# A change to a kernel

A Trainium2 kernel in raw Bass. Each change is traced through the code before it is run; then its result is given, and at the end why.

## The inputs

The reference program's inputs, by name, type and shape:

~~~text
L0_attn_x: float32 [4, 1024, 128]
L0_attn_Wqkv: float32 [128, 384]
L0_attn_Wo: float32 [128, 128]
L0_attn_conv_w: float32 [128, 7]
L0_ffn_gate_W: float32 [128, 8]
L0_ffn_W1: float32 [8, 128, 64]
L0_ffn_b1: float32 [8, 64]
L0_ffn_W2: float32 [8, 64, 128]
L0_ffn_b2: float32 [8, 128]
L0_ffn_Ws1: float32 [128, 64]
L0_ffn_bs1: float32 [64]
L0_ffn_Ws2: float32 [64, 128]
L0_ffn_bs2: float32 [128]
L0_ffn_route_scale: float32 []
~~~

## The kernel

This version passes the check below. Parts that the changes do not touch are left out, as marked.

~~~python
from contextlib import ExitStack
import numpy as np
import concourse.bass as bass
from concourse import mybir
F32 = mybir.dt.float32
BF16 = mybir.dt.bfloat16
ALU = mybir.AluOpType
ACT = mybir.ActivationFunctionType
AX_X = mybir.AxisListType.X
P = 128
HEADS = 8
HD = P // HEADS
# ... lines 13 to 15 left out
T = 1024
NT = T // P
HALF = 512
TPH = HALF // P
# ... lines 20 to 33 left out
TERM_BUFS = 4
WARM_UP = 28
FILL_SUM = 12
FILL_FRONT = 5
CH = 5
N_DMA = 16
# ... lines 40 to 42 left out
PSA_V_TOK, PSA_FK_TOK, PSA_SCORES, PSA_SCORES_T, PSA_X, PSA_K, PSA_Q, PSA_V = range(8)
# ... lines 44 to 47 left out
N_SUMS, N_SIDE = 4, 2
N_CONV_STEPS = TAPS
N_FRONT = 3
# ... lines 51 to 55 left out
def upto(b, per_batch, n):
    return b * per_batch + n
# ... lines 58 to 61 left out
def freed(b, use, half):
    return upto(b, N_PSA_FREE, PSA_AHEAD + 2 * (use - (use > PSA_SCORES_T)) + half + 1)
class Chain:
    def __init__(self, sem, per_batch):
        self.sem, self.per_batch = sem, per_batch
    def start(self, eng, b):
        self.eng, self.b, self.n = eng, b, 0
    def __call__(self, ins):
        self.n += 1
        ins.then_inc(self.sem, 1)
        self.eng.wait_ge(self.sem, upto(self.b, self.per_batch, self.n))
    def done(self):
        assert self.n == self.per_batch, (self.n, self.per_batch)
def block_kernel(nc, x, Wqkv, Wo, conv_w, gate_W, W1, b1, W2, b2, Ws1, bs1, Ws2, bs2, route_scale, out):
    B = x.shape[0]
    x_tok = x.rearrange("b (j p) c -> b p j c", p=P)
    out_tok = out.rearrange("b (j p) c -> b p j c", p=P)
    with ExitStack() as ctx:
        def sb(name, shape, dt=F32):
            return ctx.enter_context(nc.sbuf_tensor(name, shape, dt))
        def psum(name, shape, dt=F32):
            return ctx.enter_context(nc.psum_tensor(name, shape, dt))
        def sem(name):
            return ctx.enter_context(nc.semaphore(name))
        ctx.enter_context(nc.allow_non_contiguous_dma(reason="small bias vectors"))
        ident = sb("ident", [P, P])
# ... lines 88 to 97 left out
        wqkv = sb("wqkv", [P, 3 * P])
        wo = sb("wo", [P, P])
# ... lines 100 to 103 left out
        bs1c = sb("bs1c", [P, 1])
        rscale = sb("rscale", [P, 1])
        row_mean = sb("row_mean", [P, 1 + CH])
# ... lines 107 to 114 stand in the diff
        v_tok = sb("v_tok", [P, NT, P])
        bn = sb("bn", [P, NT, 6])
        mv = sb("mv", [P, NT, 2])
        neg_mean = sb("neg_mean", [P, 3, NT])
        var1, rstd1, nmr1 = sb("var1", [P, NT]), sb("rstd1", [P, NT]), sb("nmr1", [P, NT])
        ss2, var2, rstd2 = sb("ss2", [P, NT]), sb("var2", [P, NT]), sb("rstd2", [P, NT])
        ss3, var3, rstd3, nmr3 = sb("ss3", [P, NT]), sb("var3", [P, NT]), sb("rstd3", [P, NT]), sb("nmr3", [P, NT])
        ss4, var4, rstd4 = sb("ss4", [P, NT]), sb("var4", [P, NT]), sb("rstd4", [P, NT])
        squares, squares4 = sb("squares", [P, NT, P]), sb("squares4", [P, TPH, P])
        top = sb("top", [P, NT, HEADS])
        prob = sb("prob", [P, NT, NM, HEADS])
        den = sb("den", [P, NT, HEADS])
# ... lines 127 to 133 stand in the diff
        kexp, fkT = sb("kexp", [P, T]), sb("fkT", [P, T])
        qexp, fqT = sb("qexp", [P, T]), sb("fqT", [P, T])
        ksum = sb("ksum", [P, 1])
# ... lines 137 to 143 stand in the diff
        low_terms = space[:, n_terms:n_terms + T].rearrange("p (j c) -> p j c", c=P)
        hT = space[:, n_terms + T:n_terms + 2 * T]
        scoresT = space[:, 7 * T:8 * T]
        assert n_terms + 2 * T <= 8 * T
        x3T = sb("x3T", [P, T])
        gate_shared = sb("gate_shared", [P, T])
# ... lines 150 to 153 left out
        gT = sb("gT", [24, 2, HALF], BF16)
        hid = sb("hid", [P, CH, T])
        y_out = sb("y_out", [P, NT, P])
        psA = psum("psA", [P, 2, HALF])
        psG = psum("psG", [P, 2, HALF])
        psH = psum("psH", [P, HALF])
        psY = psum("psY", [P, HALF])
        psF = psum("psF", [P, 2, HALF])
        wqkv_ld, conv_ld, wo_ld, ffn_ld = sem("wqkv_ld"), sem("conv_ld"), sem("wo_ld"), sem("ffn_ld")
        x_in_ld, x_res_ld, out_stored = sem("x_in_ld"), sem("x_res_ld"), [sem(f"out_stored{h}") for h in range(2)]
        pool_set, zeros_set, consts_ready = sem("pool_set"), sem("zeros_set"), sem("consts_ready")
        ident_ready = sem("ident_ready")
        w_zeroed, w_means, w_centred = sem("w_zeroed"), sem("w_means"), sem("w_centred")
        stats1 = sem("stats1")
        bn_done = sem("bn_done")
        first_step, first_var = sem("first_step"), sem("first_var")
# ... lines 170 to 176 stand in the diff
        kv_summed, kv_ready = sem("kv_summed"), sem("kv_ready")
        prod_ready, group_summed = sem("prod_ready"), sem("group_summed")
        logit_ready, prob_ready, softmax_step = sem("logit_ready"), sem("prob_ready"), sem("softmax_step")
        v_shifted, low_ready, low_used = sem("v_shifted"), sem("low_ready"), sem("low_used")
# ... lines 181 to 187 stand in the diff
        gates_turned, shared_ready = sem("gates_turned"), sem("shared_ready")
        gate_spread, gated = sem("gate_spread"), sem("gated")
        gate_step, gT_ready, experts_summed = sem("gate_step"), sem("gT_ready"), sem("experts_summed")
        ss4_ready, out_scaled = sem("ss4_ready"), sem("out_scaled")
        out_ready = [sem(f"out_ready{h}") for h in range(2)]
        softmax_chain = Chain(softmax_step, N_SOFTMAX_STEPS)
        first_chain = Chain(first_step, N_FIRST_STEPS)
        conv_chain = Chain(conv_step, N_CONV_STEPS)
# ... lines 196 to 202 stand in the diff
            return eng.tensor_tensor(prods[:, QUADS * (s % 2) + q, t0:T], qT[:, t0:T],
                                     kT[:, PRE - off + t0:PRE - off + T], ALU.mult)
# ... lines 205 to 211 stand in the diff
            return N_HIDDEN * (u - (2 * B - 2)) + c
        def hidden_bank(u, c):
# ... lines 214 to 219 stand in the diff
            return psY[:] if u == 2 * B - 1 else psA[:, u % 2, :]
        def output_tile(u, n):
            return (psH if u == 2 * B - 1 and n >= TPH // 2 else outputs(u))[:, bass.ts(n, P)]
        def end_parts(u):
            return [range(0, TPH // 2), range(TPH // 2, TPH)] if u == 2 * B - 1 else [range(TPH)]
        def turned_gates(u):
            return (psG[0:24, 1, :] if u < 2 * B - 1 else psH[0:24, :]).bitcast(BF16)[:, 0:HALF]
        block = ctx.enter_context(nc.Block())
        @block.sync
        def _(sp):
            sp.dma_start(x_in[:], x_tok[0]).then_inc(x_in_ld, 16)
            sp.dma_start(wqkv[:], Wqkv).then_inc(wqkv_ld, 16)
            sp.dma_start(cw[:], conv_w).then_inc(conv_ld, 16)
            sp.dma_start(wo[:], Wo).then_inc(wo_ld, 16)
# ... lines 234 to 240 left out
            for part in range(3):
                sp.dma_start(w2[8 * part:8 * part + 8, 4, :], b2).then_inc(ffn_ld, 16)
# ... lines 243 to 247 left out
            def load_next(b):
                sp.wait_ge(xn_ready, upto(b, NT, NT))
                sp.dma_start(x_in[:], x_tok[b + 1]).then_inc(x_in_ld, 16)
            def load_residual(b):
                sp.wait_ge(x2_ready, upto(b, NT, 0))
                sp.dma_start(x_res[:], x_tok[b]).then_inc(x_res_ld, 16)
            def shift_v(b):
                sp.wait_ge(psA_free, freed(b, PSA_V_TOK, 1))
# ... lines 256 to 261 left out
            def store(u):
                for part in end_parts(u):
                    sp.wait_ge(out_ready[u % 2], upto(u // 2, TPH, part[-1] + 1))
                    tiles = slice(u % 2 * TPH + part[0], u % 2 * TPH + part[-1] + 1)
                    sp.dma_start(out_tok[u // 2][:, tiles], y_out[:, tiles]).then_inc(out_stored[u % 2], 16)
# ... lines 267 to 278 left out
            for half in range(2):
                sp.wait_ge(out_stored[half], upto(B, N_DMA, half * N_DMA))
        N_FFN_LD = 16 * 12
        @block.gpsimd
        def _(pool):
# ... lines 284 to 309 left out
            def more_constants():
# ... lines 311 to 321 left out
                for part in range(3):
# ... lines 323 to 326 left out
                    pool.wait_ge(pool_set, 4 + part)
                nc.gpsimd.memset(neg_half[0:1, 0:1], -0.5).then_inc(consts_ready, 1)
            def rstd_of(var, src, scale, rstd, step, value, cols):
                nc.gpsimd.tensor_scalar(var[:, cols], src, scale, EPS, ALU.mult, ALU.add).then_inc(step, 1)
# ... lines 331 to 338 left out
            def ln1(b):
# ... lines 340 to 343 left out
                rstd_of(var1, mv[:, :, 1], 1.0, rstd1, ln1_step, upto(b - 1, 2, 1), slice(0, NT)).then_inc(ln1_step, 1)
                pool.wait_ge(ln1_step, upto(b - 1, 2, 2))
                nc.gpsimd.tensor_tensor(nmr1[:], neg_mean[:, b % 3, :], rstd1[:], ALU.mult).then_inc(ln1_ready, 1)
            def add_tap(b, into, tap, added):
                nc.gpsimd.dma_start(tap_home(b, into), tap_home(b, tap), accum_op=ALU.add).then_inc(added, N_DMA)
# ... lines 349 to 352 left out
            def sum_taps_second(b):
                pool.wait_ge(tap_scaled, upto(b - 1, TAPS, 6))
                pool.wait_ge(sums_added, N_DMA * upto(b - 1, N_SUMS, 1))
                add_tap(b, 0, 4, sums_added)
                pool.wait_ge(side_added, N_DMA * upto(b - 1, N_SIDE, 1))
                add_tap(b, 2, 5, side_added)
            def sum_taps_third(b):
                pool.wait_ge(tap_scaled, upto(b - 1, TAPS, 7))
                pool.wait_ge(sums_added, N_DMA * upto(b - 1, N_SUMS, 2))
                add_tap(b, 0, 6, sums_added)
                pool.wait_ge(sums_added, N_DMA * upto(b - 1, N_SUMS, 3))
                pool.wait_ge(side_added, N_DMA * upto(b - 1, N_SIDE, 2))
                add_tap(b, 0, 2, sums_added)
            def ln2(u):
                pool.wait_ge(ss2_ready, u + 1)
                cols = slice(u % 2 * TPH, (u % 2 + 1) * TPH)
                rstd_of(var2, ss2[:, cols], 1.0 / P, rstd2, ln2_step, u + 1, cols).then_inc(ln2_ready, 1)
# ... lines 370 to 383 left out
            def add_residual(u):
                tiles = slice(0, TPH)
                pool.wait_ge(out_scaled, u // 2 + 1)
                nc.gpsimd.tensor_tensor(y_out[:, tiles, :], y_out[:, tiles, :], x2[:, tiles, :],
                                        ALU.add).then_inc(out_ready[0], TPH)
# ... lines 389 to 421 left out
        def _(act):
            def copy(dst, src):
                return nc.scalar.activation(dst, src, ACT.Copy)
            def evacuate(b, use, half, dst):
                act.wait_ge(psA_full, filled(b, use, half))
                copy(dst, psA[:, half, :]).then_inc(psA_free, 1)
# ... lines 428 to 447 stand in the diff
            def evacuate_q(b):
                for half in range(2):
                    evacuate(b - 1, PSA_Q, half, qT[:, bass.ts(half, HALF)])
            def evacuate_v(b):
                for half in range(2):
                    evacuate(b - 1, PSA_V, half, vT[:, VPRE + half * HALF:VPRE + (half + 1) * HALF])
            def scale_taps(b, taps):
                for tap in taps:
                    if tap == 0:
                        act.wait_ge(psA_free, freed(b - 1, PSA_V, 1))
# ... lines 458 to 460 left out
                        else:
                            act.wait_ge(hT_ready, upto(b - 1, 2, 0))
                    elif tap == 4:
                        act.wait_ge(fk_ready, upto(b, 1, 1))
                    elif tap == 5:
                        act.wait_ge(fq_ready, upto(b, 1, 1))
                    elif tap == 6:
                        act.wait_ge(sums_added, N_DMA * upto(b - 1, N_SUMS, 1))
                    nc.scalar.activation(tap_home(b, tap), vT[:, VPRE - tap:VPRE - tap + T], ACT.Copy,
                                         scale=cw[:, TAPS - 1 - tap:TAPS - tap]).then_inc(tap_scaled, 1)
            def features(b):
                act.wait_ge(psA_free, freed(b - 1, PSA_Q, 1))
                if b >= 2:
                    act.wait_ge(sums_added, N_DMA * upto(b - 1, N_SUMS, 0))
                nc.scalar.activation(kexp[:], kT[:, PRE:PRE + T], ACT.Exp)
                nc.scalar.activation(fkT[:], kT[:, PRE:PRE + T], ACT.Relu).then_inc(k_feat, 1)
                nc.scalar.activation(qexp[:], qT[:], ACT.Exp)
                act.wait_ge(low_used, b)
                nc.scalar.activation(fqT[:], qT[:], ACT.Relu).then_inc(q_feat, 1)
            def token_major_v(b):
                act.wait_ge(terms_ready, upto(b, NT, 0))
                for half in range(2):
                    evacuate(b, PSA_V_TOK, half, v_tok[:, half * TPH:(half + 1) * TPH, :].rearrange("p j c -> p (j c)"))
            def token_major_fk(b):
                for half in range(2):
                    evacuate(b, PSA_FK_TOK, half, fk_tok[:, half * TPH:(half + 1) * TPH, :].rearrange("p j c -> p (j c)"))
            def scores(b):
                for half in range(2):
                    evacuate(b, PSA_SCORES, half, scoresT[:, bass.ts(half, HALF)])
# ... lines 490 to 492 left out
            def unit_tiles(u):
                return range(u % 2 * TPH, (u % 2 + 1) * TPH)
# ... lines 495 to 503 stand in the diff
                    act.wait_ge(x2_ready, upto(u, TPH, n + 1))
                    last = nc.scalar.activation(squares[:, j, :], x2_of(u)[:, j, :], ACT.Square,
                                                bias=neg_mean[:, u // 2 % 3, j:j + 1], accum_out=ss3[:, j:j + 1])
                last.then_inc(ss3_ready, 1)
            def normalise3(u):
                act.wait_ge(ln3_ready, u + 1)
                for j in unit_tiles(u):
                    last = nc.scalar.activation(xn3[:, j, :], x2_of(u)[:, j, :], ACT.Identity, bias=nmr3[:, j:j + 1],
                                                scale=rstd3[:, j:j + 1])
                last.then_inc(xn3_ready, 1)
            def evacuate_x3(u):
                act.wait_ge(front_full, upto(u, N_FRONT, 1))
                copy(x3T[:, half_cols(u)], front(u, X3)).then_inc(front_free, 1)
            def gate_logits(u):
                act.wait_ge(front_full, upto(u, N_FRONT, 2))
                copy(gate_shared[:, half_cols(u)], front(u, C4)).then_inc(front_free, 1)
                act.wait_ge(front_full, upto(u, N_FRONT, 3))
                if u:
                    act.wait_ge(gate_step, upto(u - 1, N_GATE_STEPS, 1))
                nc.scalar.activation(gexp[:], front(u, LOGITS)[:, 0:TPH * EXPERTS].rearrange("p (j e) -> p j e", e=EXPERTS),
                                     ACT.Exp, scale=-1.0).then_inc(front_free, 1)
# ... lines 525 to 534 left out
            def gates_expert_major(u):
                act.wait_ge(gates_turned, u + 1)
                copy(gT[:, u % 2, :], turned_gates(u)).then_inc(gT_ready, 1)
            def gate_rows(u):
                act.wait_ge(gT_ready, u + 1)
                copy(hid[0:24, 4, half_cols(u)], gT[:, u % 2, :]).then_inc(shared_ready, 1)
            def norm4(u):
# ... lines 542 to 544 left out
                for i, part in enumerate(end_parts(u)):
                    act.wait_ge(experts_summed, u + 1 + i)
                    for n in part:
                        j = unit_tiles(u)[n]
                        last = nc.scalar.activation(kept[:, n, :], output_tile(u, n), ACT.Square,
                                                    accum_out=ss4[:, j:j + 1])
                    last.then_inc(ss4_ready, 1)
            def scale_outputs(u):
                if u >= 2:
                    act.wait_ge(out_stored[0], upto(u // 2, N_DMA, 0))
                act.wait_ge(ln4_ready, u + 1)
                for j in range(TPH):
                    last = nc.scalar.activation(y_out[:, j, :], outputs(u)[:, bass.ts(j, P)], ACT.Copy,
                                                scale=rstd4[:, j:j + 1])
                last.then_inc(out_scaled, 1)
            normalise1(0)
            act.wait_ge(psA_free, freed(-1, PSA_X, 1))
# ... lines 562 to 565 left out
            for b in range(B + 1):
                attn, ffn, more = b < B, b >= 1, b < B - 1
                u0, u1 = 2 * b - 2, 2 * b - 1
                if attn:
                    if b == 0:
                        token_major_v(b)
                    if b == 0:
                        token_major_fk(b)
                    if ffn:
# ... lines 575 to 581 stand in the diff
                        norm3_squares(u1)
                        hidden(u0, range(0, 2))
                    if more and b:
# ... lines 585 to 653 left out
        def _(dve):
# ... lines 655 to 659 left out
            def first_norm():
                dve.wait_ge(x_in_ld, N_DMA)
                first_chain.start(dve, 0)
                for half in range(2):
                    tiles = range(half * TPH, (half + 1) * TPH)
                    cols = slice(half * TPH, (half + 1) * TPH)
                    for j in tiles:
                        last = nc.vector.bn_stats(bn[:, j, :], x_in[:, j, :])
                    first_chain(last)
                    for j in tiles:
                        last = nc.vector.bn_aggr(mv[:, j, :], bn[:, j, :])
                    first_chain(last)
                    nc.vector.tensor_scalar(var1[:, cols], mv[:, cols, 1], EPS, None, ALU.add).then_inc(first_var, 1)
                for half in range(2):
                    cols = slice(half * TPH, (half + 1) * TPH)
                    dve.wait_ge(first_rstd, half + 1)
                    nc.vector.scalar_tensor_tensor(out=nmr1[:, cols], in0=mv[:, cols, 0], scalar=-1.0,
                                                   in1=rstd1[:, cols], op0=ALU.mult,
                                                   op1=ALU.mult).then_inc(first_normed, 1)
# ... lines 679 to 685 stand in the diff
                    last = nc.vector.bn_stats(bn[:, j, :], x_in[:, j, :])
                last.then_inc(bn_done, 1)
                dve.wait_ge(bn_done, upto(b - 1, 1, 1))
                for j in range(NT):
                    last = nc.vector.bn_aggr(mv[:, j, :], bn[:, j, :])
                last.then_inc(stats1, 1)
            def centre_weights():
                dve.wait_ge(consts_ready, 1)
                nc.vector.tensor_copy(identb[:], ident[:])
                dve.wait_ge(wo_ld, 16)
                nc.vector.tensor_reduce(row_mean[:, 0:1], wo[:], AX_X, ALU.add)
                dve.wait_ge(ffn_ld, N_FFN_LD)
                nc.vector.tensor_reduce(row_mean[:, 1:1 + CH], w2[:], AX_X, ALU.add).then_inc(w_means, 1)
# ... lines 699 to 701 left out
                nc.vector.tensor_scalar(wo[:], wo[:], row_mean[:, 0:1], None, ALU.subtract)
                nc.vector.tensor_tensor(w2[:], w2[:], row_mean[:, 1:1 + CH].unsqueeze(2).to_broadcast([P, CH, P]),
                                        ALU.subtract).then_inc(w_centred, 1)
            def key_features(b):
                dve.wait_ge(k_feat, upto(b, 1, 1))
                nc.vector.scalar_tensor_tensor(out=fkT[:], in0=kexp[:], scalar=1.0, in1=fkT[:], op0=ALU.min,
                                               op1=ALU.add, accum_out=ksum[:]).then_inc(fk_ready, 1)
            def query_features(b):
                dve.wait_ge(q_feat, upto(b, 1, 1))
                nc.vector.scalar_tensor_tensor(out=fqT[:], in0=qexp[:], scalar=1.0, in1=fqT[:], op0=ALU.min,
                                               op1=ALU.add).then_inc(fq_ready, 1)
# ... lines 713 to 718 stand in the diff
                for n, q in enumerate(mine):
                    product(nc.vector, s, q).then_inc(prod_ready, 1)
                    beside(n)
            def linear_state(b, beside):
# ... lines 723 to 726 left out
                nc.vector.tensor_tensor(kv[:], psY[:, 0:P], head_mask[:], ALU.mult).then_inc(kv_ready, 1)
                beside(1)
            def softmax_logits(b):
                dve.wait_ge(psA_full, filled(b, PSA_SCORES_T, 1))
                softmax_chain.start(dve, b)
                pz = psA[:].rearrange("p a (j r) -> p (a j) r", r=P)
                z0 = 32 * (M_LOW // SLOTS) + HEADS * (M_LOW % SLOTS)
                nc.vector.tensor_scalar(zden[:], pz[:, :, z0:z0 + HEADS], 1e-6, None, ALU.add)
                for half in range(2):
                    ins = nc.vector.tensor_tensor(
                        prob[:, half * TPH:(half + 1) * TPH].rearrange("p j (q s) h -> p (j q) (s h)", s=SLOTS),
                        psA[:, half, :].rearrange("p (r c) -> p r c", c=32)[:, :, 0:SLOTS * HEADS],
                        mask[:, half * TPH:(half + 1) * TPH].rearrange("p j (q s) h -> p (j q) (s h)", s=SLOTS),
                        ALU.add)
# ... lines 741 to 745 left out
            def softmax_weights(b):
                dve.wait_ge(prob_ready, upto(b, 1, 1))
                softmax_chain(nc.vector.tensor_reduce(den[:], prob[:].rearrange("p j m h -> p j h m"), AX_X, ALU.add))
# ... lines 749 to 753 left out
            def weigh_low(b):
                dve.wait_ge(low_ready, upto(b, 1, 1))
                for half, src in enumerate((psH, psY)):
                    tiles = slice(half * TPH, (half + 1) * TPH)
# ... lines 758 to 762 left out
            def weigh(b, j, beside):
# ... lines 764 to 768 left out
                def term(m0, m1, src):
                    w = prob[:, j, m0:m1, :].unsqueeze(3).to_broadcast([P, m1 - m0, HEADS, HD])
                    dst = terms[:, j % TERM_BUFS, m0:m1, :].rearrange("p m (h d) -> p m h d", d=HD)
                    return nc.vector.tensor_tensor(dst, src.rearrange("p m (h d) -> p m h d", d=HD), w, ALU.mult)
# ... lines 773 to 782 left out
            def first_conv(shifts):
                if 0 in shifts:
                    dve.wait_ge(psA_free, freed(-1, PSA_V, 1))
                    dve.wait_ge(conv_ld, N_DMA)
                    conv_chain.start(dve, 0)
                for shift in shifts:
                    v, w = vT[:, VPRE - shift:VPRE - shift + T], cw[:, TAPS - 1 - shift:TAPS - shift]
                    if shift == 0:
                        conv_chain(nc.vector.tensor_scalar(convT[0][:], v, w, None, ALU.mult))
                    else:
                        conv_chain(nc.vector.scalar_tensor_tensor(out=convT[0][:], in0=v, scalar=w, in1=convT[0][:],
                                                                  op0=ALU.mult, op1=ALU.add))
            def add_conv(b, half):
                dve.wait_ge(terms_summed, upto(b, NT, TPH * (half + 1)))
                if b:
# ... lines 798 to 809 stand in the diff
                dve.wait_ge(ln2_ready, u + 1)
# ... lines 811 to 817 stand in the diff
                bc = [P, TPH, EXPERTS]
                den_, sig, score, eq, cand, one1, rest, one2, both, g = (t[:] for t in gtmp)
                m1, c1, m2, c2, msum, mrec = (t[:] for t in gmax)
                tt, ts, red = nc.vector.tensor_tensor, nc.vector.tensor_scalar, nc.vector.tensor_reduce
                rec, copy = nc.vector.reciprocal, nc.vector.tensor_copy
                def spread(t):
                    return t.unsqueeze(2).to_broadcast(bc)
                for n in steps:
                    if n == 0:
                        dve.wait_ge(front_free, upto(u, N_FRONT, 3))
                    if n or u:
                        dve.wait_ge(gate_step, upto(u, N_GATE_STEPS, n))
                    if n == 0:
                        ins = ts(den_, gexp[:], 1.0, None, ALU.add)
                    elif n == 1:
                        ins = rec(sig, den_)
                    elif n == 2:
                        ins = ts(score, sig, rscale[:], None, ALU.mult)
                    elif n == 3:
                        ins = red(m1, score, AX_X, ALU.max)
                    elif n == 4:
                        ins = tt(eq, score, spread(m1), ALU.is_equal)
                    elif n == 5:
                        ins = tt(cand, eq, first_pref[:], ALU.mult)
                    elif n == 6:
                        ins = red(c1, cand, AX_X, ALU.max)
                    elif n == 7:
                        ins = tt(one1, cand, spread(c1), ALU.is_equal)
                    elif n == 8:
# ... lines 847 to 889 left out
            def finish(u):
                if u >= 2:
                    dve.wait_ge(out_stored[u % 2], upto(u // 2, N_DMA, 0))
                for i, part in enumerate(end_parts(u)):
                    dve.wait_ge(ln4_ready, u + 1 + i)
                    for n in part:
                        j = u % 2 * TPH + n
                        nc.vector.scalar_tensor_tensor(out=y_out[:, j, :], in0=output_tile(u, n), scalar=rstd4[:, j:j + 1],
                                                       in1=x2_of(u)[:, j, :], op0=ALU.mult,
                                                       op1=ALU.add).then_inc(out_ready[u % 2], 1)
# ... lines 900 to 902 left out
            for b in range(B + 1):
# ... lines 904 to 929 left out
                if attn:
# ... lines 931 to 944 left out
                    for j in range(NT):
# ... lines 946 to 949 left out
                        if ffn:
                            if j in (5, 7):
# ... lines 952 to 964 stand in the diff
                    for c, step in enumerate(LAST_GATE_STEPS):
                        gates(u1, range(done, step))
# ... lines 967 to 974 left out
        def _(pe):
            def claim_psA(b, use, half):
                if use == PSA_X:
                    if b >= 0:
                        pe.wait_ge(scores_read, upto(b, 2, half + 1))
                elif use == PSA_V_TOK:
                    pe.wait_ge(psA_free, freed(b - 1, PSA_V, half))
                else:
                    pe.wait_ge(psA_free, freed(b, use - 1, half))
            def turn(b, use, src, later_half=None):
                for j in range(NT):
# ... lines 986 to 990 left out
                    ins = pe.transpose(psA[:, h, cols], src(j), ident[:])
                    if j % TPH == TPH - 1:
                        ins.then_inc(psA_full, 1)
# ... lines 994 to 1000 stand in the diff
                turn(b - 1, PSA_X, lambda j: xn[:, j, :], later_half=(xn_ready, NT) if b == 0 else None)
            def project_k(b):
# ... lines 1003 to 1009 left out
            def token_major_fk(b):
                pe.wait_ge(fk_ready, upto(b, 1, 1))
# ... lines 1012 to 1018 stand in the diff
                ins.then_inc(kv_summed, 1)
            def sum_heads(b, s):
# ... lines 1021 to 1024 left out
                for half in range(2):
                    if s == 0:
                        claim_psA(b, PSA_SCORES, half)
                    cols = bass.ts(half, HALF)
                    for q in range(QUADS):
# ... lines 1030 to 1034 left out
                        ins = pe.matmul(psA[32 * q:32 * q + 32, half, :], ksum_sel[:] if low else slot_sel[:, s, :],
# ... lines 1036 to 1040 left out
                    ins.then_inc(group_summed, 1)
            def turn_scores(b):
                turn(b, PSA_SCORES_T, lambda j: scoresT[:, bass.ts(j, P)])
# ... lines 1044 to 1050 stand in the diff
                ins.then_inc(low_ready, 1)
            def sum_terms(b, j):
                pe.wait_ge(terms_ready, upto(b, NT, j + 1))
                if j == 0:
                    pe.wait_ge(low_used, b + 1)
                elif j == TPH:
                    pe.wait_ge(hT_ready, upto(b, 2, 1))
                dst = psH[:, bass.ts(j % TPH, P)]
                pe.matmul(dst, low_terms[:, j, :], ident[:], is_transpose=True, start=True, stop=False)
                live = [m for m in range(NV) if TERMS[m] < P or TERMS[m] // P <= j]
                for m in live:
                    ins = pe.matmul(dst, terms[:, j % TERM_BUFS, m, :], ident[:], is_transpose=True,
                                    start=False, stop=(m == live[-1]))
# ... lines 1064 to 1084 stand in the diff
                pe.wait_ge(xn3_ready, u + 1)
                for n, j in enumerate(unit_tiles(u)):
# ... lines 1087 to 1095 stand in the diff
            def turn_logits(u):
                pe.wait_ge(front_free, upto(u, N_FRONT, 2))
                for n, j in enumerate(unit_tiles(u)):
                    ins = pe.transpose(front(u, LOGITS)[:, bass.ts(n, EXPERTS)], gate_shared[0:EXPERTS, bass.ts(j, P)],
                                       ident[0:EXPERTS, 0:EXPERTS])
                ins.then_inc(front_full, 1)
            def hidden(u, chunks):
                for c in chunks:
                    k = last_chunk(u, c)
                    if k in (2, 3):
                        pe.wait_ge(front_free, upto(u + 1, N_FRONT, 2))
# ... lines 1107 to 1113 stand in the diff
                    pe.matmul(hidden_bank(u, c), w1[:, bass.ts(c, P)], x3T[:, half_cols(u)],
                              start=True, stop=True).then_inc(hidden_full, 1)
            def gates_expert_major(u):
# ... lines 1117 to 1119 left out
                dst = turned_gates(u)
                for n in range(TPH):
                    ins = pe.transpose(dst[:, bass.ts(n, P)], gparts[:, n].rearrange("p a e -> p (a e)"), identb[:])
                ins.then_inc(gates_turned, 1)
            def spread_gates(u, chunks):
                for c in chunks:
# ... lines 1126 to 1131 left out
                    pe.matmul(psG[:, c % 2, :], gate_sel[:, c, :], gT[:, u % 2, :], start=True, stop=True).then_inc(gate_spread, 1)
            def experts_out(u, tiles=range(TPH)):
                if u >= 2 * B - 3:
                    pe.wait_ge(scores_read, 2 * B)
                elif u % 2 == 0:
# ... lines 1137 to 1139 left out
                for n in tiles:
                    j = u % 2 * TPH + n
                    for c in (CH - 1, *range(CH - 1)):
                        if n == tiles[0] and c < CH - 1:
                            pe.wait_ge(gated, upto(u, 4, c + 1))
                        ins = pe.matmul(output_tile(u, n), hid[:, c, bass.ts(j, P)], w2[:, c, :],
                                        start=(c == CH - 1), stop=(c == CH - 2))
                    if n in [part[-1] for part in end_parts(u)]:
                        ins.then_inc(experts_summed, 1)
            def keep_busy(n, bank=psH):
                for k in range(n):
                    pe.transpose(bank[:, bass.ts(k % TPH, P)], ident[:], ident[:])
            pe.wait_ge(ident_ready, 1)
            keep_busy(WARM_UP, psG[:, 0, :])
# ... lines 1154 to 1158 left out
            for b in range(B + 1):
                attn, ffn, more = b < B, b >= 1, b < B - 1
                u0, u1 = 2 * b - 2, 2 * b - 1
                if attn:
# ... lines 1163 to 1170 left out
                    linear_state(b, b == 0)
                    if ffn:
                        turn_logits(u0)
# ... lines 1174 to 1180 stand in the diff
                    turn_scores(b)
                    if ffn:
                        hidden(u0, (3,))
# ... lines 1184 to 1274 left out
~~~

## The check

Each version is built for the chip and then run in the instruction-level simulator with its race detector on. The run must end, and the outputs must be finite and agree with the reference within bounds. A version can fail by a data race, a semaphore race, a deadlock, NaN or inf, wrong values, a read of memory that it has not written, or a refusal by the build. The simulator fills memory that was never written with NaN and refuses most reads of bytes that still belong to an earlier tile.

## Change 1, to the kernel above

~~~diff
--- before.py
+++ after.py
@@ -107,8 +107,6 @@
         x_in = sb("x_in", [P, NT, P])
         x_res = sb("x_res", [P, NT, P])
         xn = sb("xn", [P, NT, P])
-        xn_res = sb("xn_res", [P, NT, P])
-        yc = sb("yc", [P, NT, P])
         x2 = sb("x2", [P, NT, P])
         xn3 = sb("xn3", [P, NT, P])
         fk_tok = sb("fk_tok", [P, NT, P])
@@ -127,7 +125,7 @@
         rden = sb("rden", [P, NT, HEADS])
         zden = sb("zden", [P, NT, HEADS])
         v_shift = sb("v_shift", [P, len(SHIFTS), NT, P])
-        xnT = sb("xnT", [P, T])
+        xnT = [sb(f"xnT{i}", [P, T]) for i in range(2)]
         kT = sb("kT", [P, PRE + T])
         vT = sb("vT", [P, VPRE + T])
         qT = sb("qT", [P, T])
@@ -137,7 +135,7 @@
         kv = sb("kv", [P, P])
         prods = sb("prods", [P, 2 * QUADS, T])
         convT = [sb(f"convT{i}", [P, T]) for i in range(2)]
-        tapT = [sb(f"tapT{i}", [P, T]) for i in range(2)]
+        tapT = [sb(f"tapT{i}", [P, T]) for i in range(3)]
         space = prods[:].rearrange("p a t -> p (a t)")
         n_terms = TERM_BUFS * NV * P
         terms = space[:, 0:n_terms].rearrange("p (a m c) -> p a m c", a=TERM_BUFS, m=NV)
@@ -170,7 +168,7 @@
         first_rstd, first_normed = sem("first_rstd"), sem("first_normed")
         ln1_ready, ln2_ready, ln3_ready, ln4_ready = sem("ln1_ready"), sem("ln2_ready"), sem("ln3_ready"), sem("ln4_ready")
         ln1_step, ln2_step, ln3_step, ln4_step = sem("ln1_step"), sem("ln2_step"), sem("ln3_step"), sem("ln4_step")
-        xn_ready, xn_kept = sem("xn_ready"), sem("xn_kept")
+        xn_ready = sem("xn_ready")
         psA_full, psA_free, scores_read = sem("psA_full"), sem("psA_free"), sem("scores_read")
         k_feat, q_feat = sem("k_feat"), sem("q_feat")
         fk_ready, fq_ready = sem("fk_ready"), sem("fq_ready")
@@ -181,7 +179,7 @@
         terms_ready, terms_summed = sem("terms_ready"), sem("terms_summed")
         tap_scaled, sums_added, side_added = sem("tap_scaled"), sem("sums_added"), sem("side_added")
         conv_step = sem("conv_step")
-        hT_ready, y_ready, yc_ready = sem("hT_ready"), sem("y_ready"), sem("yc_ready")
+        hT_ready, y_ready = sem("hT_ready"), sem("y_ready")
         ss2_ready, x2_ready, ss3_ready, xn3_ready = sem("ss2_ready"), sem("x2_ready"), sem("ss3_ready"), sem("xn3_ready")
         front_full, front_free = sem("front_full"), sem("front_free")
         hidden_full, hidden_free = sem("hidden_full"), sem("hidden_free")
@@ -196,7 +194,7 @@
         def bank(tile):
             return tile // TPH, bass.ts(tile % TPH, P)
         def tap_home(b, tap):
-            return (convT[b % 2], tapT[0], tapT[1], xnT, kexp, qexp, tapT[0])[tap][:]
+            return (convT[b % 2], tapT[0], tapT[1], tapT[2], kexp, qexp, tapT[0])[tap][:]
         def product(eng, s, q):
             off = TERMS[SLOTS * q + s]
             t0 = HALF if off == 512 else 0
@@ -205,7 +203,7 @@
         def x2_of(u):
             return x2[:] if u < 2 * B - 2 else qexp[:].rearrange("p (j c) -> p j c", c=P)
         def front(u, use):
-            if u < 2 * B - 2:
+            if u < 2 * B - 1:
                 return psF[:, psF_bank(u, use), :]
             return psY[:] if use == C4 else psH[:]
         def last_chunk(u, c):
@@ -214,6 +212,8 @@
             if u < 2 * B - 2:
                 return psF[:, psF_bank(u, N_FRONT + c), :]
             return (psF[:, 0, :], psF[:, 1, :], psY[:], psA[:, 0, :])[LAST_BANKS[last_chunk(u, c)]]
+        def attended(half):
+            return psH[:] if half else psY[:]
         def outputs(u):
             if u < 2 * B - 3:
                 return psG[:, 0, :] if u % 2 else psY[:]
@@ -428,20 +428,17 @@
             def normalise1(b, tiles=range(NT)):
                 if b:
                     act.wait_ge(ln1_ready, upto(b - 1, 1, 1))
-                    act.wait_ge(xn_kept, upto(b - 1, 1, 1))
+                    act.wait_ge(psA_free, freed(b - 2, PSA_X, 1))
                 for j in tiles:
                     if b == 0 and j % TPH == 0:
                         act.wait_ge(first_normed, j // TPH + 1)
                     nc.scalar.activation(xn[:, j, :], x_in[:, j, :], ACT.Identity, bias=nmr1[:, j:j + 1],
                                          scale=rstd1[:, j:j + 1]).then_inc(xn_ready, 1)
-            def keep_normed(b):
-                act.wait_ge(yc_ready, upto(b, 2, 0))
-                copy(xn_res[:], xn[:]).then_inc(xn_kept, 1)
             def evacuate_x(b):
                 if b >= 2:
-                    act.wait_ge(side_added, N_DMA * upto(b - 2, N_SIDE, 1))
-                for half in range(2):
-                    evacuate(b - 1, PSA_X, half, xnT[:, bass.ts(half, HALF)])
+                    act.wait_ge(y_ready, upto(b - 1, 2, 0))
+                for half in range(2):
+                    evacuate(b - 1, PSA_X, half, xnT[b % 2][:, bass.ts(half, HALF)])
             def evacuate_k(b):
                 for half in range(2):
                     evacuate(b - 1, PSA_K, half, kT[:, PRE + half * HALF:PRE + (half + 1) * HALF])
@@ -495,9 +492,10 @@
             def half_cols(u):
                 return bass.ts(u % 2, HALF)
             def norm2(u):
-                act.wait_ge(yc_ready, u + 1)
-                for j in unit_tiles(u):
-                    last = nc.scalar.activation(squares[:, j, :], yc[:, j, :], ACT.Square, accum_out=ss2[:, j:j + 1])
+                act.wait_ge(y_ready, u + 1)
+                for n, j in enumerate(unit_tiles(u)):
+                    last = nc.scalar.activation(squares[:, j, :], attended(u % 2)[:, bass.ts(n, P)], ACT.Square,
+                                                accum_out=ss2[:, j:j + 1])
                 last.then_inc(ss2_ready, 1)
             def norm3_squares(u):
                 for n, j in enumerate(unit_tiles(u)):
@@ -575,7 +573,6 @@
                         evacuate_x3(u0)
                     if ffn:
                         gate_logits(u0)
-                    keep_normed(b)
                     if b:
                         scale_taps(b, range(5, TAPS))
                     if ffn:
@@ -679,7 +676,7 @@
                 nc.vector.tensor_scalar(neg_mean[:, 0, :], mv[:, :, 0], -1.0, None, ALU.mult)
                 for half in range(2):
                     dve.wait_ge(psA_full, filled(-1, PSA_X, half))
-                    nc.vector.tensor_copy(xnT[:, bass.ts(half, HALF)], psA[:, half, :]).then_inc(psA_free, 1)
+                    nc.vector.tensor_copy(xnT[0][:, bass.ts(half, HALF)], psA[:, half, :]).then_inc(psA_free, 1)
             def stats(b):
                 dve.wait_ge(x_in_ld, upto(b, N_DMA, N_DMA))
                 for j in range(NT):
@@ -713,6 +710,8 @@
             def products(b, s, beside=lambda n: None):
                 if s == 0:
                     dve.wait_ge(psA_free, freed(b - 1, PSA_Q, 1))
+                if s == 1:
+                    dve.wait_ge(y_ready, upto(b, 2, 0))
                 if s == 2:
                     dve.wait_ge(group_summed, upto(b, 2, 1))
                 mine = [q for q in range(QUADS) if TERMS[SLOTS * q + s] != LOW]
@@ -798,12 +797,6 @@
                     dve.wait_ge(sums_added, N_DMA * upto(b - 1, N_SUMS, N_SUMS))
                 cols = bass.ts(half, HALF)
                 nc.vector.tensor_tensor(hT[:, cols], psH[:], convT[b % 2][:, cols], ALU.add).then_inc(hT_ready, 1)
-            def add_normed(b, half):
-                dve.wait_ge(y_ready, upto(b, 2, half + 1))
-                dve.wait_ge(xn_kept, upto(b, 1, 1))
-                tiles = slice(half * TPH, (half + 1) * TPH)
-                nc.vector.tensor_tensor(yc[:, tiles, :], psY[:].rearrange("p (j c) -> p j c", c=P),
-                                        xn_res[:, tiles, :], ALU.add).then_inc(yc_ready, 1)
             def residual(u, beside=lambda n: None):
                 b, half = u // 2, u % 2
                 dve.wait_ge(x_res_ld, upto(b, N_DMA, 16))
@@ -811,7 +804,8 @@
                 if 0 < b < B - 1:
                     dve.wait_ge(out_ready[half], upto(b, TPH, 0))
                 for j in range(half * TPH, (half + 1) * TPH):
-                    nc.vector.scalar_tensor_tensor(out=x2_of(u)[:, j, :], in0=yc[:, j, :], scalar=rstd2[:, j:j + 1],
+                    nc.vector.scalar_tensor_tensor(out=x2_of(u)[:, j, :], in0=attended(half)[:, bass.ts(j % TPH, P)],
+                                                   scalar=rstd2[:, j:j + 1],
                                                    in1=x_res[:, j, :], op0=ALU.mult, op1=ALU.add).then_inc(x2_ready, 1)
                     beside(j % TPH)
             def gates(u, steps):
@@ -952,13 +946,10 @@
                                 gate_hidden(u1, range(j - 5, j - 3))
                         if j == TPH:
                             add_conv(b, 0)
-                        if j == TPH + 1:
-                            add_normed(b, 0)
                     residual(2 * b)
                     add_conv(b, 1)
                     if more:
                         key_features(b + 1)
-                    add_normed(b, 1)
                 else:
                     gates(u0, range(0, 24))
                     done = 0
@@ -994,7 +985,7 @@
             def project(b, use, part):
                 for half in range(2):
                     claim_psA(b, use, half)
-                    pe.matmul(psA[:, half, :], wqkv[:, bass.ts(part, P)], xnT[:, bass.ts(half, HALF)],
+                    pe.matmul(psA[:, half, :], wqkv[:, bass.ts(part, P)], xnT[(b + 1) % 2][:, bass.ts(half, HALF)],
                               start=True, stop=True).then_inc(psA_full, 1)
             def turn_x(b):
                 pe.wait_ge(xn_ready, upto(b, NT, TPH if b == 0 else NT))
@@ -1012,7 +1003,7 @@
                 turn(b, PSA_FK_TOK, lambda j: fkT[:, bass.ts(j, P)])
             def linear_state(b, first):
                 if not first:
-                    pe.wait_ge(yc_ready, upto(b, 2, 0))
+                    pe.wait_ge(x2_ready, upto(b, NT, -TPH))
                 pe.wait_ge(psA_free, freed(b, PSA_FK_TOK, 1))
                 for j in range(NT):
                     ins = pe.matmul(psY[:, 0:P], fk_tok[:, j, :], v_tok[:, j, :], start=(j == 0), stop=(j == NT - 1))
@@ -1044,7 +1035,7 @@
             def low(b):
                 pe.wait_ge(kv_ready, b + 1)
                 if b:
-                    pe.wait_ge(hT_ready, 2 * b)
+                    pe.wait_ge(x2_ready, upto(b, NT, 0))
                 for j in range(NT):
                     dst = (psY if j // TPH else psH)[:, bass.ts(j % TPH, P)]
                     ins = pe.matmul(dst, fqT[:, bass.ts(j, P)], kv[:], start=True, stop=True)
@@ -1064,21 +1055,19 @@
                 ins.then_inc(terms_summed, 1)
             def output(b, half):
                 pe.wait_ge(hT_ready, upto(b, 2, half + 1))
-                if half:
-                    pe.wait_ge(yc_ready, upto(b, 2, 1))
-                elif b:
+                if b and not half:
                     pe.wait_ge(out_scaled, b)
                 for j in range(TPH * half, TPH * (half + 1)):
-                    ins = pe.matmul(psY[:, bass.ts(j % TPH, P)], hT[:, bass.ts(j, P)], wo[:], start=True, stop=True)
+                    dst = attended(half)[:, bass.ts(j % TPH, P)]
+                    pe.matmul(dst, hT[:, bass.ts(j, P)], wo[:], start=True, stop=False)
+                    ins = pe.matmul(dst, xnT[b % 2][:, bass.ts(j, P)], ident[:], is_transpose=True, start=False, stop=True)
                 ins.then_inc(y_ready, 1)
             def unit_tiles(u):
                 return range(u % 2 * TPH, (u % 2 + 1) * TPH)
             def half_cols(u):
                 return bass.ts(u % 2, HALF)
             def turn_x3(u):
-                if u == 2 * B - 2:
-                    pe.wait_ge(hT_ready, 2 * B)
-                elif u == 2 * B - 1:
+                if u == 2 * B - 1:
                     pe.wait_ge(front_free, upto(u, N_FRONT, 0))
                 elif u:
                     pe.wait_ge(hidden_free, upto(u, N_HIDDEN, -1))
@@ -1087,9 +1076,7 @@
                     ins = pe.transpose(front(u, X3)[:, bass.ts(n, P)], xn3[:, j, :], ident[:])
                 ins.then_inc(front_full, 1)
             def gate_logits(u):
-                if u == 2 * B - 2:
-                    pe.wait_ge(yc_ready, 2 * B)
-                elif u < 2 * B - 2 and u:
+                if 0 < u < 2 * B - 1:
                     pe.wait_ge(hidden_free, upto(u, N_HIDDEN, 0))
                 pe.wait_ge(front_free, upto(u, N_FRONT, 1))
                 pe.matmul(front(u, C4), w1[:, 4 * P:5 * P], x3T[:, half_cols(u)], start=True, stop=True).then_inc(front_full, 1)
@@ -1107,7 +1094,9 @@
                     elif k > 3:
                         before = max(i for i in range(k) if LAST_BANKS[i] == LAST_BANKS[k])
                         pe.wait_ge(hidden_free, upto(2 * B - 2, N_HIDDEN, before + 1))
-                    elif c >= 2 or k >= 0:
+                    elif k >= 0:
+                        pe.wait_ge(front_free, upto(u, N_FRONT, N_FRONT - k))
+                    elif c >= 2:
                         pe.wait_ge(hidden_free, upto(u, N_HIDDEN, c - 1))
                     else:
                         pe.wait_ge(front_free, upto(u, N_FRONT, c + 2))
@@ -1174,7 +1163,7 @@
                     sum_heads(b, 1)
                     if ffn:
                         hidden(u0, range(0, 2))
-                    keep_busy(FILL_SUM)
+                    keep_busy(FILL_SUM, psG[:, 1, :])
                     sum_heads(b, 2)
                     if ffn:
                         hidden(u0, (2,))
~~~

### Trace

1. Hunks in order.
   - `xn_res` and `yc` are dropped (8 KiB per partition).
   - `xnT` becomes two buffers and `tapT` three (8 KiB added). The space sum does not grow.
   - Semaphores `xn_kept` and `yc_ready` go.
   - `tap_home` 3 moves from `xnT` to `tapT[2]`.
   - `front` keeps unit 2B-2 in psF. `attended(half)` names psY for half 0 and psH for half 1.
   - `normalise1` and `evacuate_x` get new waits; `keep_normed` and `add_normed` go.
   - `norm2` and `residual` read PSUM. `first_norm` writes `xnT[0]`.
   - `products` s == 1 waits `y_ready`. `project` reads `xnT[(b + 1) % 2]`.
   - `linear_state` and `low` wait `x2_ready`. `output` adds a transpose of `xnT` onto the projection.
   - `turn_x3`, `gate_logits` and `hidden` waits change for the last units. `keep_busy(FILL_SUM)` moves to psG bank 1.

2. Arithmetic of `output`. `matmul(dst, hT, wo, start=True, stop=False)` is followed by a transpose with `start=False` on the same 128 columns. The Trainium skill says a start clears the bits of the whole bank, but each tile's pair is finished before the next tile's start, so no open group loses its bits. It also says that 1- and 2-byte transposes never accumulate; `xnT`, `ident` and psY/psH are fp32, and `sum_terms` already accumulates fp32 transposes by `start=False`. The sum is the projection plus `xn` in token order, which is what `yc` held.

3. Parity of `xnT`. `first_norm` fills index 0 under `filled(-1, PSA_X, half)`. `turn_x(b)` turns with b-1 and `evacuate_x(b)` writes `xnT[b % 2]`. `project` under batch argument -1 reads index 0, under 0 index 1, under 1 index 0. The projections' callers are unprinted, but `evacuate(b - 1, PSA_K, ...)` uses the same convention. `output(b)` reads `b % 2`: batches 0, 1, 2 give 0, 1, 0. The PE has already waited for the evacuation through `claim_psA(b, PSA_K, half)`.

4. Reuse of `xnT`. Batch 2 writes index 0 after `y_ready >= 2`, the count after both halves of `output(0)`; matmuls complete in program order, so the earlier projections are done too. Batch 1 writes index 1, which nobody has used. The old `side_added` wait protected tap 3's DMA source, which now lives in `tapT[2]`.

5. Does `tapT[2]` lose its protection? For batch b, tap 3's overwrite must follow the first side add of b-1. `features(b)` waits `sums_added >= 16*4*(b-1)` for b >= 2, and the last sum is issued only after `side_added` reaches its second count. Taps 1 and 2 print no wait of their own, yet their homes need the same sums, so the order must come from `features` or the unprinted lines 458 to 460. The call order of `scale_taps` is unprinted. Tap 3 follows taps 1 and 2 in any ascending order, so the cover extends to it.

6. Reuse of `xn`. `normalise1(1)` waits `freed(-1, PSA_X, 1)`, the evacuation of batch 0's turned tiles; `normalise1(2)` waits `freed(0, PSA_X, 1)`. With `xn_res` gone, the PE turn is the only printed reader left, so this closes it.

7. psY and psH as result banks. `output(b,0)` writes psY after `hT_ready >= 2b+1` and, for b >= 1, `out_scaled >= b`, so the even unit's scaled read is over; `low_used`, waited at `sum_terms(b,0)`, ends the low read. `output(b,1)` writes psH after `hT_ready >= 2b+2`, given by `add_conv(b,1)`, psH's reader. On the read side, `norm2` waits `y_ready >= u+1`, and `residual` waits `ln2_ready`, which rests on `ss2_ready`; ACT is therefore done with the bank before DVE reads. `residual` has one PSUM tensor input, which is legal.

8. Next writers. `linear_state(1)` waits `x2_ready >= 8-4 = 4`, the end of `residual(0)`; so psY is free. `low(1)` waits `x2_ready >= 8`, the end of `residual(1)`; so psH is free. Is `low` a cycle? `residual(2b-1)`'s DVE call is unprinted. But ACT's `norm3_squares(u1)` stands before `hidden(u0, range(0, 2))`, and PE's `hidden(u0, (2,))` needs the latter's `hidden_free`, ahead of `turn_scores`. So x2 of that unit must precede the softmax logits anyway; no new cycle follows.

9. `keep_busy(FILL_SUM)` had to leave psH, which for b >= 1 may still hold `attended(1)`. In psG bank 1, the last readers are `gate_hidden` of the previous u1 on DVE, called at j = 5 and 7, ahead of `add_conv(b,1)`. The PE's `output` waited that `hT_ready`, so those reads are over. The ACT read of turned gates precedes `spread_gates`. Other `keep_busy` calls, such as one for `FILL_FRONT`, are unprinted and cannot be judged; a default-psH one early in a later iteration would be a hazard.

10. hT against products. DVE's `add_normed` used to prove that PE had read `hT`. Now s == 1 waits `y_ready >= 2b`. The low half of `space` (slots 0 to 3) is written at s == 0 without it. `hT` begins at `n_terms + T`. NV is unprinted; three groups of four quads less the low term suggest 11, so `hT` starts at 6.5T, in slots 6 and 7. That lies in s == 1's half and is covered.

11. Last units. `turn_x3(2B-2)` in psF waits `hidden_free >= 4u-1`, `gate_logits` 4u, the rule used for every earlier unit but unit 0. With seven uses per unit alternating, X3 and LOGITS take one bank and C4 the other. `hidden` k = 0 waits `front_free` 3u+3 (LOGITS read) and k = 1 waits 3u+2 (C4 read), matching banks 0 and 1 as the former `hidden_free` counts implied. Could k = 0 precede `turn_logits(2B-2)` on PE? Lines 1184 to 1274 are unprinted; `turn_x3(2B-1)` waits 3(2B-1), and k = 2 waits for that unit's C4, so the front comes before k = 2 at least. For u = 2B-1, psH and psY are free because `xn3_ready` follows both residuals.

12. Removed DVE steps. `residual(2b)` needs `output(b,0)`, which needs only `add_conv(b,0)` at j = 4, so the DVE is not waiting on its own later work.

13. Weighing. No printed line gives a fault. The riskiest new access is the DVE and ACT read of psH held into the next batch, closed by `pe.wait_ge(x2_ready, upto(b, NT, 0))` in `low` and by the moved filler. The doubts left are unprinted: another filler on psH and the last iteration's PE order. The forecast is a pass.

Verdict before the run: it passes the check (chance of passing: 75 in 100).

### Result

The version passed the check. It also gave the right result on a Trainium2 chip.

## Why change 1 passed

A near version failed with a data race:

~~~text
RaceCondition: Single-core race (core 0)
WRITE(prods) without proper synchronization with prior op READ(prods) which is PE instruction #229, but this WRITE is only synchronized with PE instructions through #228.
Prior Instruction I-2304 :  PE Matmult wait:S[hT_ready]>=2 out=[dt.float32@psH_set:[[512, 128], [1, 128]]] in=[dt.float32@wo_set:[[128, 128], [1, 128]], dt.float32@prods_set+7168:[[8192, 128], [1, 128]]] start_tensor_calc=True stop_tensor_calc=False tile_size=(128, 128) tile_position=(0, 0) 
[cut]
~~~

From that version to this one:

~~~diff
--- before.py
+++ after.py
@@ -204,5 +204,5 @@
             return x2[:] if u < 2 * B - 2 else qexp[:].rearrange("p (j c) -> p j c", c=P)
         def front(u, use):
-            if u < 2 * B - 2:
+            if u < 2 * B - 1:
                 return psF[:, psF_bank(u, use), :]
             return psY[:] if use == C4 else psH[:]
@@ -711,4 +711,6 @@
                 if s == 0:
                     dve.wait_ge(psA_free, freed(b - 1, PSA_Q, 1))
+                if s == 1:
+                    dve.wait_ge(y_ready, upto(b, 2, 0))
                 if s == 2:
                     dve.wait_ge(group_summed, upto(b, 2, 1))
@@ -1066,7 +1068,5 @@
                 return bass.ts(u % 2, HALF)
             def turn_x3(u):
-                if u == 2 * B - 2:
-                    pe.wait_ge(hT_ready, 2 * B)
-                elif u == 2 * B - 1:
+                if u == 2 * B - 1:
                     pe.wait_ge(front_free, upto(u, N_FRONT, 0))
                 elif u:
@@ -1077,7 +1077,5 @@
                 ins.then_inc(front_full, 1)
             def gate_logits(u):
-                if u == 2 * B - 2:
-                    pe.wait_ge(x2_ready, upto(B - 1, NT, TPH))
-                elif u < 2 * B - 2 and u:
+                if 0 < u < 2 * B - 1:
                     pe.wait_ge(hidden_free, upto(u, N_HIDDEN, 0))
                 pe.wait_ge(front_free, upto(u, N_FRONT, 1))
@@ -1097,5 +1095,7 @@
                         before = max(i for i in range(k) if LAST_BANKS[i] == LAST_BANKS[k])
                         pe.wait_ge(hidden_free, upto(2 * B - 2, N_HIDDEN, before + 1))
-                    elif c >= 2 or k >= 0:
+                    elif k >= 0:
+                        pe.wait_ge(front_free, upto(u, N_FRONT, N_FRONT - k))
+                    elif c >= 2:
                         pe.wait_ge(hidden_free, upto(u, N_HIDDEN, c - 1))
                     else:
@@ -1164,5 +1164,5 @@
                     if ffn:
                         hidden(u0, range(0, 2))
-                    keep_busy(FILL_SUM)
+                    keep_busy(FILL_SUM, psG[:, 1, :])
                     sum_heads(b, 2)
                     if ffn:
~~~

The change most easily breaks where `hT` shares `prods` with the next batch's products. `dve.wait_ge(y_ready, upto(b, 2, 0))` at `s == 1` keeps it right.

The message's reader is `output(0, 1)`: `wait:S[hT_ready]>=2`, out in psH, in at `prods_set+7168`. Half 1 starts 512 into `hT`, so `hT` runs from 6656 to 7680, in slots 6 and 7 of 1024. `product` at `s == 1` writes slots `QUADS * (s % 2) + q`, 4 to 7.

The message cuts off the writer; likely it is DVE's `s == 1` product of batch 1. DVE knew PE only through #228, likely the last `sum_terms` matmul, via `terms_summed` in `add_conv(0, 1)`. Nothing told it that #229 had read `hT`.

Before the change, `add_normed(b, 1)` gave that order: its `dve.wait_ge(y_ready, upto(b, 2, half + 1))` stood on DVE. The change deletes it. The near version lacks the new wait; here batch 1 waits for `y_ready >= 2`, which the last matmul of `output(0, 1)` raises. The Trainium skill says matmuls complete in program order, so every read of `hT` is over.

The deciding rule, from the message: a write by one engine to bytes that another engine has read needs a wait covering the earlier read.

The trace in hindsight. The forecast was right. Step 10 decided it: it names `add_normed` as the lost order and the `s == 1` wait as its replacement. Its NV of 11 was a guess; 7168 - 512 = 6656 confirms the 6.5T start.

Step 12 is false: "needs only `add_conv(b,0)`". For b >= 1, `output(b, 0)` also waits `pe.wait_ge(out_scaled, b)`, as step 7 itself says.

Step 13 ranks psH first; the near version failed at `hT`.

Steps 3, 5, 8, 9 and 11 rest partly on left-out lines: call orders, the side adds, DVE's residual call, other fillers, `psF_bank` and `LAST_BANKS`. The pass settles these doubts for the simulator run; the right result on the chip shows no harm there, without proving each order.

To carry over. When a change deletes an instruction whose wait also proved that another engine had finished reading a shared buffer, find the next writer of those bytes and check that it has its own wait for that read.
